# A change to a kernel

A Trainium2 kernel in raw Bass. Each change is traced through the code before it is run; then its result is given, and at the end why.

## The inputs

The reference program's inputs, by name, type and shape:

~~~text
x: float32 [10000, 1024]
src: int32 [5000]
dst: int32 [5000]
L0_gnn_rms_w: float32 [1024]
L0_gnn_W_down: float32 [1024, 256]
L0_gnn_Wl: float32 [256, 256]
L0_gnn_Wr: float32 [256, 256]
L0_gnn_att: float32 [4, 64]
L0_gnn_W_up: float32 [256, 1024]
L0_ffn_w1: float32 [64, 1024]
L0_ffn_b1: float32 [64]
L0_ffn_w2: float32 [1024, 64]
L0_ffn_b2: float32 [1024]
L1_gnn_W: float32 [1024, 1024]
L1_gnn_b: float32 [1024]
L1_ffn_w_gate: int32 [48, 1024]
L1_ffn_w_up: int32 [48, 1024]
L1_ffn_w_down: int32 [1024, 48]
~~~

## The kernel

This version passes the check below. Parts that the changes do not touch are left out, as marked.

~~~python
from contextlib import ExitStack
import concourse.bass as bass
from concourse import mybir
FP32 = mybir.dt.float32
BF16 = mybir.dt.bfloat16
FP16 = mybir.dt.float16
I32 = mybir.dt.int32
ALU = mybir.AluOpType
ACT = mybir.ActivationFunctionType
AX = mybir.AxisListType
RMAX = bass.bass_isa.ReduceOp.absmax
P = 128
N, D, E = 10000, 1024, 5000
HID, HEADS, FFN1, FFN2 = 256, 4, 64, 48
HD = HID // HEADS
KT = D // P
TPB = 4
BLK = TPB * P
NB = -(-N // BLK)
NP = NB * BLK
NT = NP // P
ET = -(-E // P)
EP = ET * P
UPROW = 64
LN_EPS, RMS_EPS, DEN_EPS = 1e-5, 1e-6, 1e-16
SLOPE, QP, MIN_RANGE = 0.2, 127.0, 1e-6
MAGIC = 1.5 * 2.0 ** 23
SKIP = float(2 ** 20)
FAR = -1.0e30
YSCALE, WMAX = 2.0 ** 10, 2.0 ** 12
LEAD = 16
class Chain:
    def __init__(self, eng, sem, base=0):
        self.eng, self.sem, self.base, self.n = eng, sem, base, 0
    def link(self, ins):
        self.n += 1
        ins.then_inc(self.sem, 1)
        self.eng.wait_ge(self.sem, self.base + self.n)
def rsqrt_rest(nc, ch, var, sd, r, tmp):
    ch.link(nc.vector.reciprocal(r, sd))
# ... lines 41 to 44 left out
def build(nc, x, xT, src_row, dst_row, src_col, dst_col, rms_w, W_down, Wl, Wr, att, W_up,
          w1T, b1, w2T, b2, gcnT, gcn_b, w_gateT, w_upT, w_downT, ident_in, out):
    T = nc.dram_tensor("node_rows", [NP, 2 * HID], FP32).ap()
    X1 = nc.dram_tensor("x1_rows", [NP, D], FP32).ap()
    X3 = nc.dram_tensor("x3_rows", [NP, D], FP32).ap()
    HP = nc.dram_tensor("h_rows", [NP, D], FP32).ap()
    DIS_D = nc.dram_tensor("dis_rows", [NP, 1], FP32).ap()
    by_src = nc.dram_tensor("by_src", [EP, 2], FP32).ap()
    sorted_key = [nc.dram_tensor(f"sorted_{n}", [EP, 1], FP32).ap() for n in ("src", "dst")]
    by_dst = nc.dram_tensor("by_dst", [EP, 2], FP32).ap()
    T_half = T.rearrange("n (h c) -> (n h) c", h=2)
    keep = ExitStack()
    used = []
    def maker(ctx):
        def sb(name, shape, dt=FP32):
            return ctx.enter_context(nc.sbuf_tensor(name, shape, dt))
        def ps(name, shape, dt=FP32):
            return ctx.enter_context(nc.psum_tensor(name, shape, dt))
        def sem(name):
            used.append(ctx.enter_context(nc.semaphore(name)))
            return used[-1]
        return sb, ps, sem
    def clear_used():
        with nc.Block() as block:
            @block.sync
            def _(sp):
                numbers = sorted(s.num for s in used)
                assert numbers == list(range(numbers[0], numbers[-1] + 1))
                sp.sem_clear(range(numbers[0], numbers[-1] + 1))
        used.clear()
    def rows(ap, i, b, width):
        return ap[bass.ds(i * (2 * BLK) + b * BLK, BLK), 0:width].rearrange("(j p) d -> p j d", p=P)
# ... lines 77 to 85 stand in the diff
        e127 = sbk("e127", [P, 1])
        scal = sbk("scal", [P, 16])
        w1q = sbk("w1q", [P, KT, FFN1], BF16)
        w2q = sbk("w2q", [FFN1 + 3, D], BF16)
        b1c = sbk("b1c", [FFN1, 2])
        with ExitStack() as ctx:
            sb, ps, sem = maker(ctx)
            SORT_FIRST, SORT_PER, HOT_PER = 4, 3, 5
            SORT_BLOCKS = (ET - SORT_FIRST) // SORT_PER
            assert SORT_BLOCKS % 2 == 0 and HOT_PER * (NB - SORT_BLOCKS) == ET
            scratch = sb("scratch", [P, EP], I32)
            junk = scratch[:, 0:EP // 2].bitcast(BF16)
            junk_act = scratch[:, EP // 2:EP].bitcast(BF16)
            key = [sb(f"key{k}", [P, EP]) for k in range(2)]
            col_int = [sb(f"col_int{k}", [P, ET], I32) for k in range(2)]
# ... lines 101 to 106 left out
            pos = [sb(f"pos{k}", [P, ET], I32) for k in range(2)]
            tri = sb("tri", [P, P])
            iota = sb("iota", [P, P])
            hi_int = sb("hi_int", [P, ET], I32)
            lo_int = sb("lo_int", [P, ET], I32)
# ... lines 112 to 141 left out
            s_chain = sem("project_chain")
# ... lines 143 to 181 left out
            with nc.Block() as block:
                @block.sync
                def _(sp):
                    for s in leads:
                        sp.sem_inc(s, LEAD)
# ... lines 187 to 192 left out
                    for k, (r, c) in enumerate(((src_row, src_col), (dst_row, dst_col))):
                        if k:
                            sp.wait_ge(s_conv, 1)
                        sp.dma_start(scratch[:, :], r.partition_broadcast(P)).then_inc(loaded[k], 16)
# ... lines 197 to 200 left out
                    def part(i, s, sorts, hots, more):
                        b = i * 2 + s
                        if more:
                            sp.wait_ge(s_xt_free, LEAD + b)
                            sp.dma_start(xt[:, 1 - s], xT[:, bass.ds((b + 1) * BLK, BLK)].rearrange(
                                "(k p) n -> p k n", p=P)).then_inc(s_xt[1 - s], 16)
                        sp.wait_ge(s_xb_free, b + 1)
                        sp.dma_start(xb[:, s], rows(x, i, s, D)).then_inc(s_xb[s], 16)
# ... lines 209 to 213 left out
                    with nc.allow_non_contiguous_dma(reason="one value of every node or edge"):
                        sp.dma_start(DIS_D.rearrange("(t p) o -> p (t o)", p=P), dis[:, :]).then_inc(s_end, 16)
                        sp.wait_ge(s_scat, 16 * 2 * ET)
                        for k, table in enumerate((by_src, by_dst)):
                            sp.dma_start(sorted_key[k], table[:, 0:1]).then_inc(s_end, 16)
# ... lines 219 to 221 left out
                def _(pool):
                    nc.gpsimd.memset(tri[:, :], 1.0).then_inc(s_const, 1)
                    nc.gpsimd.memset(e127[:, :], 0.0).then_inc(s_const, 1)
# ... lines 225 to 279 left out
                def _(act):
                    def sign(t):
                        act.wait_ge(s_shift, LEAD + t)
                        nc.scalar.activation(junk_act, key[1][:, :], ACT.Sign, bias=col[:, bass.ds(t, 1), 1:2].rearrange(
                            "p a b -> p (a b)"), scale=-1.0, accum_out=count[1][:, bass.ds(t, 1)]).then_inc(s_sign, 1)
                    def copy_xd(b, s):
                        for m in range(2):
                            act.wait_ge(s_xd, LEAD + b * 2 + m + 1)
                            act.wait_ge(s_lr, LEAD + b * TPB - TPB)
                            nc.scalar.activation(xdT[:, s, m, :], p_xd[:, s, m, :], ACT.Copy).then_inc(s_xde, 1)
                        act.sem_inc(s_xt_free, 1)
# ... lines 291 to 294 left out
                    def part(i, s, sorts, hots, more):
# ... lines 296 to 313 left out
                        act.dma_start(rows(T, i, s, 2 * HID), lr[:, s]).then_inc(s_lrfree[s], 16)
# ... lines 315 to 320 left out
                def _(dve):
# ... lines 322 to 327 left out
                    dve.sem_inc(s_wf, 1)
                    dve.wait_ge(loaded[0], 32)
                    ch.link(nc.vector.tensor_scalar(key[0][:, :], scratch[:, :], 0.25, None, ALU.add))
                    dve.sem_inc(s_conv, 1)
# ... lines 332 to 335 left out
                    dve.sem_inc(s_wc, 1)
# ... lines 337 to 343 left out
                    dve.sem_inc(s_key, 1)
# ... lines 345 to 348 left out
                    dve.sem_inc(s_xb_free, 2)
# ... lines 350 to 354 left out
                    STEPS = 8
                    base = ch.n
                    def rank(t, ch):
# ... lines 358 to 369 left out
                        dve.sem_inc(s_shift, 1)
# ... lines 371 to 375 left out
                    def finish_ranks(ch):
# ... lines 377 to 381 left out
                        dve.sem_inc(s_pos, 1)
# ... lines 383 to 395 left out
                        dve.sem_inc(s_b2, 1)
                    FINISH = 5 + 7 + 5
                    after = base + SORT_BLOCKS * per_sort + FINISH
                    def part(i, s, sorts, hots, more):
# ... lines 400 to 409 left out
                        dve.sem_inc(s_xb_free, 1)
# ... lines 411 to 417 left out
                        dve.sem_inc(s_var, 1)
# ... lines 419 to 423 left out
                        dve.sem_inc(s_r, 1)
                        for u in range(1, sorts):
                            rank(b * SORT_PER + SORT_FIRST + u, ch)
                        if hots:
                            dve.wait_ge(s_hist, LEAD + (b - SORT_BLOCKS) * HOT_PER)
                            for u in range(hots):
                                c1 = bass.ds((b - SORT_BLOCKS) * HOT_PER + u, 1)
                                nc.vector.tensor_scalar(one_lo[:, u, :], iota[:, :], lo[:, c1], None, ALU.is_equal)
                                nc.vector.tensor_scalar(one_hi[:, u, :], iota[:, 0:NT], hi[:, c1], None,
                                                        ALU.is_equal).then_inc(s_hot, 1)
                        assert ch.n == (per_sort if sorts else STEPS), ch.n
                    with dve.Fori(0, SORT_BLOCKS // 2) as i:
                        for s in range(2):
                            part(i, s, SORT_PER, 0, True)
                    ch = Chain(dve, s_chain, base + SORT_BLOCKS * per_sort)
                    finish_ranks(ch)
                    assert ch.n == FINISH, ch.n
                    with dve.Fori(SORT_BLOCKS // 2, NB // 2) as i:
                        for s in range(2):
                            part(i, s, 0, HOT_PER, True)
                    ch = Chain(dve, s_chain, after + (NB - SORT_BLOCKS) * STEPS)
                    dve.wait_ge(s_hist, LEAD + ET + 1)
                    nc.vector.tensor_scalar(deg[:, 0, :], hist[:, :], 1.0, None, ALU.add).then_inc(s_deg, 1)
                    dve.wait_ge(s_dsd, 1)
# ... lines 448 to 645 stand in the diff
            mean1 = sbn("mean1", [P, NT])
            r1 = sbn("r1", [P, NT])
            far1 = sbn("far1", [P, 2, NT])
            hT = sbn("hT", [FFN1, NP])
            hmax = sbn("hmax", [P, NB])
            whi = sbn("whi", [P, KT, D], FP16)
            wlo = sbn("wlo", [P, KT, D], FP16)
            gscale = sbn("gscale", [P, 2])
            with ExitStack() as ctx:
                mix(nc, maker(ctx), T, x, X1, W_up, gcnT, whi, wlo, gscale, ident, mean1, r1, far1)
            with ExitStack() as ctx:
                quant1(nc, maker(ctx), X1, identb, w1q, b1c, scal, mean1, r1, far1, hT, hmax)
            with ExitStack() as ctx:
                conv(nc, maker(ctx), rows, X1, X3, HP, gcn_b, whi, wlo, gscale, w2q, ident, dis, scal, hT, hmax)
        with ExitStack() as ctx:
# ... lines 661 to 666 stand in the diff
            dve.wait_ge(*x_ready(j))
        for h in range(2):
            last = nc.vector.bn_stats(st[:, j, h, :], xs[:, j, h * 512:(h + 1) * 512])
    ch.link(last)
    nc.vector.memset(small[:, 4, :], 0.0)
    for j in range(TPB):
        last = nc.vector.bn_aggr(mv[:, j, :], st[:, j])
    ch.link(last)
    ch.link(nc.vector.tensor_scalar(small[:, 0, :], mv[:, :, 1], LN_EPS, None, ALU.add))
    dve.sem_inc(s_var, 1)
# ... lines 677 to 679 left out
STAT_STEPS = 9
def run_blocks(eng, part, slots):
    with eng.Fori(0, NB // slots - 1) as i:
# ... lines 683 to 686 left out
def block_rows(ap, b, width):
    return ap[bass.ds(b * BLK, BLK), 0:width].rearrange("(j p) d -> p j d", p=P)
def mix(nc, made, T, x, X1, W_up, gcnT, whi, wlo, gscale, ident, mean1, r1, far1):
    sb, ps, sem = made
# ... lines 691 to 693 left out
    g = sb("g", [P, 2, TPB, HID])
# ... lines 695 to 701 left out
    carry = sb("carry_mix", [P, TPB])
# ... lines 703 to 710 left out
    s_chain = sem("mix_chain")
    s_g = [sem(f"g_loaded{s}") for s in range(2)]
# ... lines 713 to 722 left out
    with nc.Block() as block:
        @block.sync
        def _(sp):
            for s in leads:
                sp.sem_inc(s, LEAD)
            sp.dma_start(g[:, 0], block_rows(T, 0, HID)).then_inc(s_g[0], 16)
            sp.dma_start(wu[:, :, :], W_up.rearrange("(k p) n -> p k n", p=P)).then_inc(s_w, 16)
            def part(b, s, left):
                if left:
                    sp.wait_ge(s_t, LEAD + b * 2)
                    sp.dma_start(g[:, 1 - s], block_rows(T, b + 1, HID)).then_inc(s_g[1 - s], 16)
                sp.wait_ge(s_x_free, b + 1)
                sp.dma_start(xb[:, s], block_rows(x, b, D)).then_inc(s_x[s], 16)
            run_blocks(sp, part, 2)
        @block.gpsimd
        def _(pool):
# ... lines 739 to 742 left out
            for k in range(KT):
# ... lines 744 to 748 left out
                nc.gpsimd.tensor_tensor(wlo[:, k, :], wst[:, k, :], whi[:, k, :], ALU.subtract).then_inc(s_pool, 1)
            pool.wait_ge(s_pool, 3 * KT)
        @block.tensor
        def _(pe):
            def turn(b, s, loads):
                pe.wait_ge(s_g[s], loads)
# ... lines 755 to 776 left out
        def _(act):
            def copy(b, s):
                for m in range(2):
                    act.wait_ge(s_t, LEAD + b * 2 + m + 1)
                    act.wait_ge(s_p, LEAD + b * TPB - TPB)
                    nc.scalar.activation(gT[:, s, m, :], p_t[:, m, :], ACT.Copy).then_inc(s_te, 1)
            copy(0, 0)
            def part(b, s, left):
                if left:
                    copy(b + 1, 1 - s)
                act.wait_ge(s_var, b + 1)
                nc.scalar.activation(small[:, 1, :], small[:, 0, :], ACT.Sqrt).then_inc(s_sd, 1)
                act.wait_ge(s_x1, LEAD + b * TPB + TPB)
                act.dma_start(block_rows(X1, b, D), x1[:, s]).then_inc(s_out[s], 16)
# ... lines 791 to 794 left out
        def _(dve):
            dve.sem_inc(s_x_free, 2)
            STEPS = STAT_STEPS + 3
            OFFSET = 3
            def part(b, s, left):
# ... lines 800 to 811 left out
                dve.sem_inc(s_x_free, 1)
# ... lines 813 to 818 left out
                dve.sem_inc(s_var, 1)
# ... lines 820 to 834 left out
            dve.sem_inc(s_gsc, 1)
            assert ch.n == OFFSET
            run_blocks(dve, part, 2)
def quant1(nc, made, X1, identb, w1q, b1c, scal, mean1, r1, far1, hT, hmax):
    sb, ps, sem = made
    SLOTS = 4
# ... lines 841 to 849 left out
    s_chain = sem("quant_chain")
    s_top = sem("top_ready")
    s_topall = sem("top_all")
    s_x = [sem(f"q_x1_loaded{s}") for s in range(SLOTS)]
# ... lines 854 to 862 left out
    with nc.Block() as block:
        @block.sync
        def _(sp):
            for s in leads:
                sp.sem_inc(s, LEAD)
            for s in range(SLOTS - 1):
                sp.dma_start(xb[:, s], block_rows(X1, s, D)).then_inc(s_x[s], 16)
            def part(b, s, left):
                if left >= SLOTS - 1:
                    n = (s - 1) % SLOTS
                    sp.wait_ge(s_x_free, LEAD + b)
                    sp.dma_start(xb[:, n], block_rows(X1, b + SLOTS - 1, D)).then_inc(s_x[n], 16)
            run_blocks(sp, part, SLOTS)
        @block.gpsimd
        def _(pool):
            pool.wait_ge(s_top, 1)
            nc.gpsimd.partition_all_reduce(top[:, :], top[:, :], P, RMAX).then_inc(s_topall, 1)
# ... lines 880 to 891 left out
            def part(b, s, left):
                if left:
                    for j in range(TPB):
                        turn(b + 1, j)
                pe.wait_ge(s_te, LEAD + b * TPB + TPB)
                pe.wait_ge(s_hg, LEAD + b - 1)
                for k in range(KT):
                    last = nc.tensor.matmul(p_h[0:FFN1, s % 2, :], w1q[:, k, :], yT[:, s % 2, k, :], start=(k == 0),
                                            stop=(k == KT - 1))
                last.then_inc(s_h, 1)
            run_blocks(pe, part, SLOTS)
        @block.scalar
        def _(act):
            def copy(b, u):
                act.wait_ge(s_h, LEAD + b - 1)
                for j in range(TPB):
                    act.wait_ge(s_t, LEAD + b * TPB + j + 1)
                    nc.scalar.activation(yT[:, u, :, j * P:(j + 1) * P],
                                         p_t[:, j % 2, :].rearrange("p (k n) -> p k n", k=KT),
                                         ACT.Copy).then_inc(s_te, 1)
            copy(0, 0)
            def part(b, s, left):
                if left:
                    copy(b + 1, (s + 1) % 2)
                act.wait_ge(s_h, LEAD + b + 1)
                nc.scalar.activation(hT[:, bass.ds(b * BLK, BLK)], p_h[0:FFN1, s % 2, :], ACT.Gelu,
                                     bias=b1c[:, 1:2], scale=scal[0:FFN1, 5:6]).then_inc(s_hg, 1)
            run_blocks(act, part, SLOTS)
        @block.vector
        def _(dve):
# ... lines 922 to 927 left out
            nc.vector.tensor_reduce(top[:, :], a[:, :], AX.X, ALU.max).then_inc(s_top, 1)
# ... lines 929 to 936 left out
            base = ch.n
            def quantise(b, slot, loads):
# ... lines 939 to 949 left out
                dve.sem_inc(s_x_free, 1)
# ... lines 951 to 955 left out
            def part(b, s, left):
                if left:
                    quantise(b + 1, (s + 1) % SLOTS, (b - s) * 4 + (32 if s == SLOTS - 1 else 16))
                largest(b)
# ... lines 960 to 963 left out
def conv(nc, made, rows, X1, X3, HP, gcn_b, whi, wlo, gscale, w2q, ident, dis, scal, hT, hmax):
    sb, ps, sem = made
# ... lines 966 to 984 left out
    s_chain = sem("conv_chain")
# ... lines 986 to 1007 left out
    CHAIN = STAT_STEPS + 1
# ... lines 1009 to 1014 left out
    with nc.Block() as block:
        @block.sync
        def _(sp):
            for s in leads:
                sp.sem_inc(s, LEAD)
            sp.dma_start(brow[:, :], gcn_b.partition_broadcast(P)).then_inc(s_w, 16)
# ... lines 1021 to 1024 left out
            def part(i, s, front, _):
                b = i * 2 + s
                if front:
                    sp.wait_ge(s_x3[1 - s], LEAD + (i + s) * 16 * TPB)
                    sp.dma_start(xb[:, 1 - s], rows(X1, i + s, 1 - s, D)).then_inc(s_x[1 - s], 16)
                for j in range(TPB):
                    t = b * TPB + j
                    sp.wait_ge(s_fin, t + 1)
                    sp.dma_start(X3[bass.ds(t * P, P), :], xb[:, s, j, :]).then_inc(s_x3[s], 16)
# ... lines 1034 to 1037 left out
        def _(pool):
            nc.gpsimd.memset(ones[:, :], 1.0).then_inc(s_ones, 1)
            pool.wait_ge(s_top, 1)
            nc.gpsimd.partition_all_reduce(top[:, :], top[:, :], P, RMAX).then_inc(s_topall, 1)
# ... lines 1042 to 1083 left out
        def _(act):
# ... lines 1085 to 1092 left out
            def high(t, u):
                act.wait_ge(s_t, LEAD + t + 1)
                act.wait_ge(s_h, LEAD + t - 1)
                nc.scalar.activation(yhi[:, u, :], p_t[:, :], ACT.Copy).then_inc(s_hi, 1)
# ... lines 1097 to 1100 left out
            def part(i, s, front, _):
                b = i * 2 + s
                for j in range(TPB):
# ... lines 1104 to 1113 left out
                    nc.scalar.activation(hb[:, j, :], hb[:, j, :], ACT.Copy,
                                         scale=dis[:, bass.ds(t, 1)]).then_inc(s_hd, 1)
                    act.wait_ge(s_hd, t + 1)
                    act.dma_start(HP[bass.ds(t * P, P), :], hb[:, j, :]).then_inc(s_hp[j], 16)
# ... lines 1118 to 1121 left out
        def _(dve):
            ch = Chain(dve, s_chain)
            nc.vector.tensor_reduce(top[:, :], hmax[:, :], AX.X, ALU.max).then_inc(s_top, 1)
# ... lines 1125 to 1128 left out
            base = ch.n
# ... lines 1130 to 1148 left out
            def moments(bb, slot, last):
# ... lines 1150 to 1157 left out
                dve.sem_inc(s_var, 1)
# ... lines 1159 to 1164 left out
            def low(t, u):
                dve.wait_ge(s_hi, LEAD + t + 1)
                nc.vector.tensor_tensor(ylo[:, u, :], p_t[:, :], yhi[:, u, :], ALU.subtract).then_inc(s_lo, 1)
# ... lines 1168 to 1192 left out
def edges(nc, made, s_de, s_g, s_sct, X3, HP, DIS_D, by_src, sorted_src, e127):
    sb, ps, sem = made
    KB = sb("KB_e", [P, EP])
    cols = sb("cols_e", [P, 4, ET])
    prev = sb("prev_e", [P, 1 + ET])
    idx = sb("idx_e", [P, 3, ET], I32)
    de = sb("dis_e", [P, ET])
    H = sb("H_e", [P, 4, D])
    X = sb("X_e", [P, 4, D])
    OS = sb("OS_e", [P, 2, D])
    SM = sb("SM_e", [P, 2, 2, P])
    p_o = ps("p_o_e", [P, 2, D])
    s_in = sem("e_loaded")
    s_chain = sem("e_chain")
    s_idx = sem("e_indices")
    s_sm = sem("e_masks")
    s_o = sem("e_sums")
    s_oe = sem("e_sums_copied")
    s_res = sem("e_rows_ready")
    with nc.Block() as block:
        @block.sync
        def _(sp):
            for s in (s_oe, s_res):
                sp.sem_inc(s, LEAD)
            sp.dma_start(KB[:, :], sorted_src[:, 0].partition_broadcast(P)).then_inc(s_in, 16)
            with nc.allow_non_contiguous_dma(reason="one value of every edge"):
                sp.dma_start(cols[:, 0, :], sorted_src.rearrange("(t p) o -> p (t o)", p=P)).then_inc(s_in, 16)
                sp.dma_start(cols[:, 1, :], by_src.rearrange("(t p) o -> p t o", p=P)[:, :, 1]).then_inc(s_in, 16)
                sp.dma_start(cols[:, 2, 0:ET - 1], sorted_src[1:EP - P + 1].rearrange(
                    "(t p) o -> p (t o)", p=P)).then_inc(s_in, 16)
                sp.dma_start(cols[0:P - 1, 2, ET - 1:ET], sorted_src[EP - P + 1:EP]).then_inc(s_in, 16)
                sp.dma_start(cols[P - 1:P, 2, ET - 1:ET], sorted_src[0:1]).then_inc(s_in, 16)
# ... lines 1225 to 1252 left out
        def _(dve):
# ... lines 1254 to 1266 left out
            def masks(t, s):
                kb = KB[:, bass.ds(t * P, P)]
# ... lines 1269 to 1280 left out
        def _(act):
            with act.Fori(0, ET // 4) as i:
                for s in range(4):
                    t = i * 4 + s
                    act.wait_ge(s_o, t + 1)
                    act.wait_ge(s_res, LEAD + t)
                    nc.scalar.activation(OS[:, s % 2, :], p_o[:, s % 2, :], ACT.Copy).then_inc(s_oe, 1)
# ... lines 1288 to 1302 left out
def gated(nc, made, X3, w_gateT, w_upT, w_downT, ident, out):
    sb, ps, sem = made
    M = UPROW + FFN2
    SLOTS = 4
# ... lines 1307 to 1324 left out
    p_o = ps("p_o_g", [P, D])
# ... lines 1326 to 1330 left out
    s_chain = sem("gated_chain")
# ... lines 1332 to 1343 left out
    s_o = sem("g_out_in_psum")
    s_fin = sem("g_out_ready")
    leads = (*s_out, s_t, s_lo, s_hh, s_fin, s_gu)
    CHAIN = STAT_STEPS + 1
# ... lines 1348 to 1355 left out
    with nc.Block() as block:
# ... lines 1357 to 1366 left out
            def part(b, s, left):
                if left >= SLOTS - 1:
                    n = (s - 1) % SLOTS
                    sp.wait_ge(s_out[n], LEAD + (b - s) * 4 + (16 if s else 0))
                    sp.dma_start(xb[:, n], xrows(X3, b + SLOTS - 1)).then_inc(s_x[n], 16)
                sp.wait_ge(s_fin, LEAD + b * TPB + TPB)
                sp.dma_start(xrows(out, b), xb[:, s]).then_inc(s_out[s], 16)
# ... lines 1374 to 1377 left out
        def _(pool):
            nc.gpsimd.memset(wi[:, :, :], 0).then_inc(s_wz, 1)
            pool.wait_ge(s_top, 1)
            nc.gpsimd.partition_all_reduce(top[:, :], top[:, :], P, RMAX).then_inc(s_topall, 1)
# ... lines 1382 to 1409 left out
            def part(b, s, left):
                for j in range(TPB):
                    if left:
                        turn(b * TPB + TPB + j, j)
                    down(b, j, s % 2)
                if left:
                    gate_up(b + 1, (s + 1) % 2)
            run(pe, part)
        @block.scalar
        def _(act):
# ... lines 1420 to 1434 left out
            def front(b, slot):
                for j in range(TPB):
                    high(b, slot % 2, j)
                    if j < 2:
                        norm(b, slot, j + 2)
# ... lines 1440 to 1444 left out
            def part(b, s, left):
                if left:
                    norm(b + 1, (s + 1) % SLOTS, 0)
                    norm(b + 1, (s + 1) % SLOTS, 1)
                act.wait_ge(s_gu, LEAD + b + 1)
                nc.scalar.activation(hh[:, s % 2, :], p_g[0:FFN2, s % 2, :], ACT.Silu,
                                     scale=unscale[0:FFN2, 1:2]).then_inc(s_si, 1)
                if left:
                    front(b + 1, (s + 1) % SLOTS)
                if left > 1:
                    deviation(b + 2, s % 2)
            run(act, part)
        @block.vector
        def _(dve):
# ... lines 1459 to 1495 left out
            base = 2 * CHAIN
# ... lines 1497 to 1515 left out
            base2 = ch.n
# ... lines 1517 to 1567 left out
~~~

## The check

Each version is built for the chip and then run in the instruction-level simulator with its race detector on. The run must end, and the outputs must be finite and agree with the reference within bounds. A version can fail by a data race, a semaphore race, a deadlock, NaN or inf, wrong values, a read of memory that it has not written, or a refusal by the build. The simulator fills memory that was never written with NaN and refuses most reads of bytes that still belong to an earlier tile.

## Change 1, to the kernel above

~~~diff
--- before.py
+++ after.py
@@ -77,9 +77,9 @@
     with keep:
         sbk, _, _ = maker(keep)
         s_scat, s_sct, s_de, *more = [keep.enter_context(nc.semaphore(n)) for n in (
-            "scattered", "rows_scattered", "e_dis", "edge_rows0", "edge_rows1", *(f"e_rows{t}" for t in range(4)),
+            "scattered", "rows_scattered", "e_dis", *(f"edge_rows{t}" for t in range(4)), *(f"e_rows{t}" for t in range(4)),
             *(f"e_scattered{t}" for t in range(4)))]
-        s_gat, s_ge, s_sce = more[0:2], more[2:6], more[6:10]
+        s_gat, s_ge, s_sce = more[0:4], more[4:8], more[8:12]
         ident = sbk("ident", [P, P])
         identb = sbk("identb", [P, P], BF16)
         dis = sbk("dis", [P, NT])
@@ -448,198 +448,7 @@
                     rsqrt_rest(nc, ch, deg[:, 0, :], deg[:, 1, :], dis[:, :], deg[:, 2, :])
                     dve.sem_inc(s_dis, 1)
         with ExitStack() as ctx:
-            sb, ps, sem = maker(ctx)
-            XS = sb("XS", [P, ET, HID])
-            XLD = sb("XLD", [P, ET, HID])
-            KB = sb("KB", [P, EP])
-            a_row = sb("a_row", [P, HID])
-            lg = [sb(f"lg{k}", [HEADS, EP]) for k in range(4)]
-            step = sb("step", [HEADS, EP + 1], BF16)
-            cols = sb("cols", [P, 4, ET])
-            prev = sb("prev", [P, 1 + ET])
-            idx = sb("idx", [P, 4, ET], I32)
-            msg = sb("msg", [P, 2, 2 * HID])
-            lgc = sb("lgc", [P, 2, 2 * HEADS])
-            pw = sb("pw", [P, 3, ET * HEADS])
-            SM = sb("SM", [P, 2, 2, P])
-            OS = sb("OS", [P, 2, HID])
-            p_lg = ps("p_lg", [HEADS, 2, 4, P])
-            p_w = ps("p_w", [P, 3, ET * HEADS])
-            p_o = ps("p_o", [P, 2, 512])
-            s_in = sem("edges_loaded")
-            s_chain = sem("attend_chain")
-            s_idx = sem("attend_indices")
-            s_g = s_gat
-            s_lgc = sem("logits_ready")
-            s_lgt = sem("logits_turned")
-            s_lge = sem("logits_copied")
-            s_dif = sem("shifted_logits")
-            s_exp = sem("exps_ready")
-            s_sc = sem("scans_ready")
-            s_pt = sem("weights_turned")
-            s_v = sem("weighted_rows")
-            s_o = sem("sums_in_psum")
-            s_oe = sem("sums_copied")
-            s_res = sem("rows_ready")
-            NE = ET // 2
-            with nc.Block() as block:
-                @block.sync
-                def _(sp):
-                    for s in (s_lgt, s_lge, s_oe, s_res, s_o):
-                        sp.sem_inc(s, LEAD)
-                    sp.dma_start(KB[:, :], sorted_key[1][:, 0].partition_broadcast(P)).then_inc(s_in, 16)
-                    with nc.allow_non_contiguous_dma(reason="one value of every edge"):
-                        sp.dma_start(cols[:, 0, :], sorted_key[1].rearrange("(t p) o -> p (t o)", p=P)).then_inc(s_in, 16)
-                        sp.dma_start(cols[:, 1, :], by_dst.rearrange("(t p) o -> p t o", p=P)[:, :, 1]).then_inc(s_in, 16)
-                        sp.dma_start(cols[:, 2, 0:ET - 1], sorted_key[1][1:EP - P + 1].rearrange(
-                            "(t p) o -> p (t o)", p=P)).then_inc(s_in, 16)
-                        sp.dma_start(cols[0:P - 1, 2, ET - 1:ET], sorted_key[1][EP - P + 1:EP]).then_inc(s_in, 16)
-                        sp.dma_start(cols[P - 1:P, 2, ET - 1:ET], sorted_key[1][0:1]).then_inc(s_in, 16)
-                    sp.dma_start(a_row[:, :], att.partition_broadcast(P)).then_inc(s_in, 16)
-                @block.gpsimd
-                def _(pool):
-                    pool.wait_ge(s_idx, 1)
-                    for t in range(ET):
-                        s = t % 2
-                        if t >= 2:
-                            pool.wait_ge(s_lgc, t - 1)
-                        nc.gpsimd.indirect_dma_start(XS[:, t, :], None, T_half, bass.IndirectOffsetOnAxis(
-                            ap=idx[:, 1, t:t + 1], axis=0)).then_inc(s_g[s], 16)
-                        nc.gpsimd.indirect_dma_start(XLD[:, t, :], None, T_half, bass.IndirectOffsetOnAxis(
-                            ap=idx[:, 0, t:t + 1], axis=0)).then_inc(s_g[s], 16)
-                        nc.gpsimd.indirect_dma_start(msg[:, s, HID:2 * HID], None, T_half, bass.IndirectOffsetOnAxis(
-                            ap=idx[:, 2, t:t + 1], axis=0)).then_inc(s_g[s], 16)
-                    for t in range(ET):
-                        pool.wait_ge(s_res, LEAD + t + 1)
-                        nc.gpsimd.indirect_dma_start(
-                            T_half, bass.IndirectOffsetOnAxis(ap=idx[:, 3, t:t + 1], axis=0),
-                            XLD[:, t, :], None, bounds_check=2 * NP - 1, oob_is_err=False).then_inc(s_sct, 16)
-                    pool.wait_ge(s_sct, 16 * ET)
-                @block.scalar
-                def _(act):
-                    for k in range(2):
-                        act.wait_ge(s_dif, k + 1)
-                        nc.scalar.activation(lg[k][:, :], lg[k][:, :], ACT.Exp).then_inc(s_exp, 1)
-                    with act.Fori(0, NE) as i:
-                        for s in range(2):
-                            act.wait_ge(s_o, LEAD + i * 2 + s + 1)
-                            act.wait_ge(s_res, LEAD + i * 2 + s)
-                            nc.scalar.activation(OS[:, s, :], p_o[:, s, 0:HID], ACT.Copy).then_inc(s_oe, 1)
-                @block.vector
-                def _(dve):
-                    ch = Chain(dve, s_chain)
-                    dve.wait_ge(s_in, 16 * 7)
-                    ch.link(nc.vector.tensor_scalar(idx[:, 0, :], cols[:, 0, :], 2.0, None, ALU.mult))
-                    ch.link(nc.vector.tensor_scalar(idx[:, 1, :], cols[:, 1, :], 2.0, None, ALU.mult))
-                    ch.link(nc.vector.tensor_scalar(idx[:, 2, :], cols[:, 0, :], 2.0, 1.0, ALU.mult, ALU.add))
-                    dve.sem_inc(s_idx, 1)
-                    ch.link(nc.vector.memset(prev[:, 0:1], -1.0))
-                    ch.link(nc.vector.tensor_copy(prev[:, 1:1 + ET], cols[:, 0, :]))
-                    ch.link(nc.vector.memset(OS[:, :, :], 0.0))
-                    ch.link(nc.vector.tensor_tensor(cols[:, 3, :], cols[:, 0, :], cols[:, 2, :], ALU.is_equal))
-                    ch.link(nc.vector.tensor_scalar(cols[:, 3, :], cols[:, 3, :], SKIP, None, ALU.mult))
-                    ch.link(nc.vector.tensor_tensor(cols[:, 3, :], cols[:, 3, :], cols[:, 0, :], ALU.add))
-                    ch.link(nc.vector.tensor_scalar(idx[:, 3, :], cols[:, 3, :], 2.0, None, ALU.mult))
-                    ch.link(nc.vector.memset(step[:, :], 0.0))
-                    ch.link(nc.vector.tensor_tensor(step[:, 1:EP], KB[0:HEADS, 1:EP], KB[0:HEADS, 0:EP - 1],
-                                                    ALU.is_equal))
-                    ch.link(nc.vector.tensor_scalar(step[:, :], step[:, :], -FAR, FAR, ALU.mult, ALU.add))
-                    base = ch.n
-                    STEPS = 4
-                    with dve.Fori(0, NE) as i:
-                        for s in range(2):
-                            t = i * 2 + s
-                            ch = Chain(dve, s_chain, t * STEPS + base)
-                            dve.wait_ge(s_g[s], i * 48 + 48)
-                            ch.link(nc.vector.tensor_tensor(
-                                msg[:, s, 0:HID], XS[:, bass.ds(t, 1), :].rearrange("p o c -> p (o c)"),
-                                msg[:, s, HID:2 * HID], ALU.add))
-                            ch.link(nc.vector.tensor_tensor(
-                                msg[:, s, HID:2 * HID], XLD[:, bass.ds(t, 1), :].rearrange("p o c -> p (o c)"),
-                                msg[:, s, HID:2 * HID], ALU.add))
-                            ch.link(nc.vector.scalar_tensor_tensor(msg[:, s, :], msg[:, s, :], SLOPE, msg[:, s, :],
-                                                                   ALU.mult, ALU.max))
-                            ch.link(nc.vector.tensor_tensor(
-                                msg[:, s, :].rearrange("p (a c) -> p a c", a=2),
-                                msg[:, s, :].rearrange("p (a c) -> p a c", a=2),
-                                a_row[:, None, :].broadcast_to([P, 2, HID]), ALU.mult))
-                            dve.wait_ge(s_lgt, LEAD + t)
-                            nc.vector.tensor_reduce(lgc[:, s, :], msg[:, s, :].rearrange("p (a c) -> p a c", c=HD),
-                                                    AX.X, ALU.add).then_inc(s_lgc, 1)
-                            if s == 1:
-                                dve.wait_ge(s_lgt, LEAD + t + 1)
-                                for k in range(2):
-                                    last = nc.vector.tensor_copy(
-                                        lg[k][:, bass.ds(i * 2 * P, 2 * P)],
-                                        p_lg[:, k, 0:2, :].rearrange("h a e -> h (a e)"))
-                                last.then_inc(s_lge, 1)
-                    ch = Chain(dve, s_chain, base + STEPS * ET)
-                    dve.wait_ge(s_lge, LEAD + NE)
-                    ch.link(nc.vector.tensor_tensor_scan(lg[2][:, :], step[:, 0:EP], lg[0][:, :], FAR, ALU.add, ALU.max))
-                    ch.link(nc.vector.tensor_tensor_scan(lg[3][:, ::-1], step[:, 1:EP + 1][:, ::-1], lg[0][:, ::-1],
-                                                         FAR, ALU.add, ALU.max))
-                    ch.link(nc.vector.tensor_tensor(lg[2][:, :], lg[2][:, :], lg[3][:, :], ALU.max))
-                    ch.link(nc.vector.tensor_tensor(lg[2][:, :], lg[2][:, :], lg[1][:, :], ALU.max))
-                    for k in range(2):
-                        nc.vector.tensor_tensor(lg[k][:, :], lg[k][:, :], lg[2][:, :],
-                                                ALU.subtract).then_inc(s_dif, 1)
-                    ch.link(nc.vector.tensor_scalar(step[:, :], step[:, :], 0.0, None, ALU.is_ge))
-                    dve.wait_ge(s_exp, 2)
-                    ch.link(nc.vector.tensor_tensor_scan(lg[3][:, :], step[:, 0:EP], lg[0][:, :], 0.0, ALU.mult, ALU.add))
-                    ch.link(nc.vector.tensor_tensor(lg[3][:, :], lg[3][:, :], lg[1][:, :], ALU.add))
-                    ch.link(nc.vector.tensor_scalar(lg[3][:, :], lg[3][:, :], DEN_EPS, None, ALU.add))
-                    ch.link(nc.vector.reciprocal(lg[3][:, :], lg[3][:, :]))
-                    dve.sem_inc(s_sc, 1)
-                    dve.wait_ge(s_pt, 1)
-                    ch.link(nc.vector.tensor_copy(pw[:, :, :], p_w[:, :, :]))
-                    base2 = ch.n + base + STEPS * ET
-                    STEPS2 = 3
-                    def per_head(k, t):
-                        return pw[:, k, bass.ds(t * HEADS, HEADS)].unsqueeze(2).broadcast_to([P, HEADS, HD])
-                    def heads(ap):
-                        return ap.rearrange("p (h c) -> p h c", h=HEADS)
-                    with dve.Fori(0, NE) as i:
-                        for s in range(2):
-                            t = i * 2 + s
-                            ch = Chain(dve, s_chain, t * STEPS2 + base2)
-                            xs = XS[:, bass.ds(t, 1), :].rearrange("p o c -> p (o c)")
-                            xld = XLD[:, bass.ds(t, 1), :].rearrange("p o c -> p (o c)")
-                            kb = KB[:, bass.ds(t * P, P)]
-                            ch.link(nc.vector.tensor_tensor(heads(xs), heads(xs), per_head(0, t), ALU.mult))
-                            dve.wait_ge(s_o, LEAD + t)
-                            nc.vector.tensor_scalar(SM[:, s, 0, :], kb, cols[:, 0, bass.ds(t, 1)], None, ALU.is_equal)
-                            nc.vector.tensor_scalar(SM[:, s, 1, :], kb, prev[:, bass.ds(t, 1)], e127[:, 0:1],
-                                                    ALU.is_equal, ALU.mult).then_inc(s_v, 1)
-                            ch.link(nc.vector.tensor_tensor(heads(xld), heads(xld), per_head(1, t), ALU.mult))
-                            dve.wait_ge(s_oe, LEAD + t + 1)
-                            ch.link(nc.vector.tensor_tensor(xld, xld, OS[:, s, :], ALU.add))
-                            nc.vector.tensor_tensor(heads(xld), heads(xld), per_head(2, t), ALU.mult).then_inc(s_res, 1)
-                @block.tensor
-                def _(pe):
-                    with pe.Fori(0, NE) as i:
-                        for s in range(2):
-                            pe.wait_ge(s_lgc, i * 2 + s + 1)
-                            pe.wait_ge(s_lge, LEAD + i)
-                            for k in range(2):
-                                last = nc.tensor.transpose(p_lg[:, k, s, :], lgc[:, s, k * HEADS:(k + 1) * HEADS],
-                                                           ident[:, :])
-                            last.then_inc(s_lgt, 1)
-                    pe.wait_ge(s_sc, 1)
-                    for t in range(ET):
-                        for j, k in enumerate((0, 1, 3)):
-                            last = nc.tensor.transpose(p_w[:, j, t * HEADS:(t + 1) * HEADS],
-                                                       lg[k][:, t * P:(t + 1) * P], ident[0:HEADS, 0:HEADS])
-                    last.then_inc(s_pt, 1)
-                    with pe.Fori(0, NE) as i:
-                        for s in range(2):
-                            t = i * 2 + s
-                            pe.wait_ge(s_v, t + 1)
-                            nc.tensor.matmul(p_o[:, s, 0:HID], SM[:, s, 0, :],
-                                             XS[:, bass.ds(t, 1), :].rearrange("p o c -> p (o c)"),
-                                             start=True, stop=False)
-                            pe.wait_ge(s_oe, LEAD + t)
-                            nc.tensor.matmul(p_o[:, s, 0:HID], SM[:, s, 1, :], OS[:, 1 - s, :],
-                                             start=False, stop=True).then_inc(s_o, 1)
+            attend(nc, maker(ctx), T, T_half, by_dst, sorted_key[1], att, ident, e127, s_gat, s_sct)
         clear_used()
         with ExitStack() as node_ctx:
             sbn, _, _ = maker(node_ctx)
@@ -661,6 +470,239 @@
             edges(nc, maker(ctx), s_de, s_ge, s_sce, X3, HP, DIS_D, by_src, sorted_key[0], e127)
         with ExitStack() as ctx:
             gated(nc, maker(ctx), X3, w_gateT, w_upT, w_downT, ident, out)
+def attend(nc, made, T, T_half, by_dst, sorted_dst, att, ident, e127, s_g, s_sct):
+    sb, ps, sem = made
+    SLOTS = len(s_g)
+    NE = ET // 2
+    W = HID + HEADS
+    XS = sb("XS", [P, ET, W])
+    XLD = sb("XLD", [P, ET, HID])
+    R = sb("R", [P, SLOTS, 2, 2 * HID])
+    KB = sb("KB", [P, EP])
+    a_row = sb("a_row", [P, HID])
+    lg = [sb(f"lg{k}", [HEADS, EP]) for k in range(2)]
+    step = sb("step", [HEADS, EP + 1], BF16)
+    cols = sb("cols", [P, 4, ET])
+    prev = sb("prev", [P, 1 + ET])
+    idx = sb("idx", [P, 3, ET], I32)
+    msg = sb("msg", [P, 2, 2, HID])
+    lgc = sb("lgc", [P, SLOTS, 2, 2, HEADS])
+    LC = sb("LC", [P, ET, 2, HEADS])
+    PX = sb("PX", [P, ET, 2, HEADS])
+    peak = sb("peak", [P, ET, HEADS])
+    selfden = sb("selfden", [P, ET, HEADS])
+    den = sb("den", [P, 2, HEADS])
+    SM = sb("SM", [P, 2, 2, 2, P])
+    OS = sb("OS", [P, 2, W])
+    p_lg = ps("p_lg", [HEADS, 2, 2, P])
+    p_w = ps("p_w", [P, 2, 512])
+    p_o = ps("p_o", [P, 4, 512])
+    s_in = sem("edge_ends_loaded")
+    s_in2 = sem("targets_loaded")
+    s_chain = sem("attend_chain")
+    s_idx = sem("attend_indices")
+    s_add = sem("messages_ready")
+    s_xc = sem("target_rows_kept")
+    s_lgc = sem("logits_ready")
+    s_lgt = sem("logits_turned")
+    s_lge = sem("logits_copied")
+    s_dif = sem("shifted_logits")
+    s_exp = sem("exps_ready")
+    s_sc = sem("scans_ready")
+    s_pt = sem("peaks_turned")
+    s_v = sem("weighted_rows")
+    s_o = sem("sums_in_psum")
+    s_oe = sem("sums_copied")
+    s_res = sem("rows_ready")
+    def tiles(ap, q):
+        return ap[:, bass.ds(q * 2, 2)]
+    def heads(ap):
+        return ap.rearrange("p a (h c) -> p a h c", h=HEADS)
+    def to_heads(ap):
+        return ap.unsqueeze(3).broadcast_to([P, 2, HEADS, HD])
+    with nc.Block() as block:
+        @block.sync
+        def _(sp):
+            for s in (s_lge, s_oe, s_res, s_o):
+                sp.sem_inc(s, LEAD)
+            with nc.allow_non_contiguous_dma(reason="one value of every edge"):
+                sp.dma_start(cols[:, 0, :], sorted_dst.rearrange("(t p) o -> p (t o)", p=P)).then_inc(s_in, 16)
+                sp.dma_start(cols[:, 1, :], by_dst.rearrange("(t p) o -> p t o", p=P)[:, :, 1]).then_inc(s_in, 16)
+                sp.dma_start(a_row[:, :], att.partition_broadcast(P)).then_inc(s_in2, 16)
+                sp.dma_start(KB[:, :], sorted_dst[:, 0].partition_broadcast(P)).then_inc(s_in2, 16)
+                sp.dma_start(cols[:, 2, 0:ET - 1], sorted_dst[1:EP - P + 1].rearrange(
+                    "(t p) o -> p (t o)", p=P)).then_inc(s_in2, 16)
+                sp.dma_start(cols[0:P - 1, 2, ET - 1:ET], sorted_dst[EP - P + 1:EP]).then_inc(s_in2, 16)
+                sp.dma_start(cols[P - 1:P, 2, ET - 1:ET], sorted_dst[0:1]).then_inc(s_in2, 16)
+        @block.gpsimd
+        def _(pool):
+            pool.wait_ge(s_idx, 1)
+            for q in range(NE):
+                r = q % SLOTS
+                if q >= SLOTS:
+                    pool.wait_ge(s_add, q - SLOTS + 1)
+                    pool.wait_ge(s_xc, q - SLOTS + 1)
+                for u in range(2):
+                    t = q * 2 + u
+                    nc.gpsimd.indirect_dma_start(XS[:, t, 0:HID], None, T_half, bass.IndirectOffsetOnAxis(
+                        ap=idx[:, 1, t:t + 1], axis=0)).then_inc(s_g[r], 16)
+                    nc.gpsimd.indirect_dma_start(R[:, r, u, :], None, T, bass.IndirectOffsetOnAxis(
+                        ap=idx[:, 0, t:t + 1], axis=0)).then_inc(s_g[r], 16)
+            for t in range(ET):
+                if t % 2 == 0:
+                    pool.wait_ge(s_res, LEAD + t // 2 + 1)
+                nc.gpsimd.indirect_dma_start(
+                    T_half, bass.IndirectOffsetOnAxis(ap=idx[:, 2, t:t + 1], axis=0),
+                    XLD[:, t, :], None, bounds_check=2 * NP - 1, oob_is_err=False).then_inc(s_sct, 16)
+            pool.wait_ge(s_sct, 16 * ET)
+        @block.scalar
+        def _(act):
+            with act.Fori(0, NE // SLOTS) as i:
+                for r in range(SLOTS):
+                    q = i * SLOTS + r
+                    act.wait_ge(s_g[r], i * 64 + 64)
+                    nc.scalar.activation(tiles(XLD, q), R[:, r, :, 0:HID], ACT.Copy).then_inc(s_xc, 1)
+                    act.wait_ge(s_lgc, q + 1)
+                    nc.scalar.activation(tiles(LC, q), lgc[:, r], ACT.Copy)
+                    act.wait_ge(s_lgt, q + 1)
+                    nc.scalar.activation(lg[0][:, bass.ds(q * 2 * P, 2 * P)],
+                                         p_lg[:, r % 2].rearrange("h a e -> h (a e)"), ACT.Copy).then_inc(s_lge, 1)
+            act.wait_ge(s_dif, 1)
+            nc.scalar.activation(PX[:, :, :, :], LC[:, :, :, :], ACT.Exp).then_inc(s_exp, 1)
+            with act.Fori(0, NE // 2) as i:
+                for s in range(4):
+                    t = i * 4 + s
+                    act.wait_ge(s_o, LEAD + t + 1)
+                    nc.scalar.activation(OS[:, s % 2, :], p_o[:, s, 0:W], ACT.Copy).then_inc(s_oe, 1)
+        @block.vector
+        def _(dve):
+            ch = Chain(dve, s_chain)
+            dve.wait_ge(s_in, 32)
+            nc.vector.tensor_copy(idx[:, 0, :], cols[:, 0, :])
+            ch.link(nc.vector.tensor_scalar(idx[:, 1, :], cols[:, 1, :], 2.0, None, ALU.mult))
+            dve.sem_inc(s_idx, 1)
+            ch.link(nc.vector.memset(prev[:, 0:1], 0.0))
+            ch.link(nc.vector.tensor_scalar(prev[:, 1:1 + ET], cols[:, 0, :], 1.0, None, ALU.add))
+            ch.link(nc.vector.tensor_scalar(prev[:, :], prev[:, :], e127[:, 0:1], -1.0, ALU.mult, ALU.add))
+            ch.link(nc.vector.memset(OS[:, :, :], 0.0))
+            dve.wait_ge(s_in2, 16 * 5)
+            ch.link(nc.vector.tensor_tensor(cols[:, 3, :], cols[:, 0, :], cols[:, 2, :], ALU.is_equal))
+            ch.link(nc.vector.tensor_scalar(cols[:, 3, :], cols[:, 3, :], SKIP, None, ALU.mult))
+            ch.link(nc.vector.tensor_tensor(cols[:, 3, :], cols[:, 3, :], cols[:, 0, :], ALU.add))
+            ch.link(nc.vector.tensor_scalar(idx[:, 2, :], cols[:, 3, :], 2.0, None, ALU.mult))
+            ch.link(nc.vector.memset(step[:, :], 0.0))
+            ch.link(nc.vector.tensor_tensor(step[:, 1:EP], KB[0:HEADS, 1:EP], KB[0:HEADS, 0:EP - 1], ALU.is_equal))
+            ch.link(nc.vector.tensor_scalar(step[:, :], step[:, :], -FAR, FAR, ALU.mult, ALU.add))
+            base = ch.n
+            STEPS = 4
+            with dve.Fori(0, NE // SLOTS) as i:
+                for r in range(SLOTS):
+                    q = i * SLOTS + r
+                    ch = Chain(dve, s_chain, q * STEPS + base)
+                    dve.wait_ge(s_g[r], i * 64 + 64)
+                    nc.vector.tensor_tensor(msg[:, :, 0, :], tiles(XS, q)[:, :, 0:HID], R[:, r, :, HID:2 * HID],
+                                            ALU.add)
+                    ch.link(nc.vector.tensor_tensor(msg[:, :, 1, :], R[:, r, :, 0:HID], R[:, r, :, HID:2 * HID],
+                                                    ALU.add))
+                    dve.sem_inc(s_add, 1)
+                    ch.link(nc.vector.scalar_tensor_tensor(msg[:, :, :, :], msg[:, :, :, :], SLOPE, msg[:, :, :, :],
+                                                           ALU.mult, ALU.max))
+                    ch.link(nc.vector.tensor_tensor(
+                        msg[:, :, :, :].rearrange("p a k c -> p (a k) c"),
+                        msg[:, :, :, :].rearrange("p a k c -> p (a k) c"),
+                        a_row[:, None, :].broadcast_to([P, 4, HID]), ALU.mult))
+                    dve.wait_ge(s_lge, LEAD + q - SLOTS + 1)
+                    ch.link(nc.vector.tensor_reduce(
+                        lgc[:, r].rearrange("p a k h -> p (a k h)"),
+                        msg[:, :, :, :].rearrange("p a k (h c) -> p (a k h) c", c=HD), AX.X, ALU.add))
+                    dve.sem_inc(s_lgc, 1)
+            ch = Chain(dve, s_chain, base + STEPS * NE)
+            dve.wait_ge(s_lge, LEAD + NE)
+            ch.link(nc.vector.tensor_tensor_scan(lg[1][:, :], step[:, 0:EP], lg[0][:, :], FAR, ALU.add, ALU.max))
+            dve.sem_inc(s_sc, 1)
+            nc.vector.tensor_tensor_scan(lg[0][:, ::-1], step[:, 1:EP + 1][:, ::-1], lg[0][:, ::-1],
+                                         FAR, ALU.add, ALU.max).then_inc(s_sc, 1)
+            dve.wait_ge(s_pt, 2)
+            def turned(k):
+                return p_w[:, k, 0:ET * HEADS].rearrange("p (t h) -> p t h", h=HEADS)
+            ch.link(nc.vector.tensor_copy(peak[:, :, :], turned(0)))
+            ch.link(nc.vector.tensor_tensor(peak[:, :, :], peak[:, :, :], turned(1), ALU.max))
+            ch.link(nc.vector.tensor_tensor(peak[:, :, :], peak[:, :, :], LC[:, :, 1, :], ALU.max))
+            for k in range(2):
+                last = nc.vector.tensor_tensor(LC[:, :, k, :], LC[:, :, k, :], peak[:, :, :], ALU.subtract)
+            last.then_inc(s_dif, 1)
+            dve.wait_ge(s_exp, 1)
+            nc.vector.tensor_copy(XS[:, :, HID:W], PX[:, :, 0, :])
+            ch.link(nc.vector.tensor_scalar(selfden[:, :, :], PX[:, :, 1, :], DEN_EPS, None, ALU.add))
+            def front(q, s):
+                xs = heads(tiles(XS, q)[:, :, 0:HID])
+                xld = heads(tiles(XLD, q))
+                nc.vector.tensor_tensor(xs, xs, to_heads(tiles(PX, q)[:, :, 0, :]), ALU.mult)
+                kb = KB[:, bass.ds(q * 2 * P, 2 * P)].rearrange("p (a e) -> p a e", a=2)
+                dve.wait_ge(s_o, LEAD + q * 2 - 2)
+                nc.vector.tensor_tensor(SM[:, s, 0], kb, cols[:, 0, bass.ds(q * 2, 2)].unsqueeze(2).broadcast_to(
+                    [P, 2, P]), ALU.is_equal)
+                nc.vector.tensor_tensor(SM[:, s, 1], kb, prev[:, bass.ds(q * 2, 2)].unsqueeze(2).broadcast_to(
+                    [P, 2, P]), ALU.is_equal).then_inc(s_v, 1)
+                nc.vector.tensor_tensor(xld, xld, to_heads(tiles(PX, q)[:, :, 1, :]), ALU.mult)
+            STEPS2 = 2
+            base2 = base + STEPS * NE + ch.n
+            def back(q, s):
+                ch = Chain(dve, s_chain, q * STEPS2 + base2)
+                xld = heads(tiles(XLD, q))
+                sums = p_o[:, 2 * s:2 * s + 2, 0:HID]
+                dve.wait_ge(s_o, LEAD + q * 2 + 2)
+                nc.vector.tensor_tensor(den[:, :, :], tiles(selfden, q), p_o[:, 2 * s:2 * s + 2, HID:W], ALU.add)
+                ch.link(nc.vector.tensor_tensor(tiles(XLD, q), tiles(XLD, q), sums, ALU.add))
+                ch.link(nc.vector.reciprocal(den[:, :, :], den[:, :, :]))
+                nc.vector.tensor_tensor(xld, xld, to_heads(den[:, :, :]), ALU.mult).then_inc(s_res, 1)
+            front(0, 0)
+            with dve.Fori(0, NE // 2 - 1) as i:
+                for s in range(2):
+                    front(i * 2 + s + 1, 1 - s)
+                    back(i * 2 + s, s)
+            front(NE - 1, 1)
+            back(NE - 2, 0)
+            back(NE - 1, 1)
+        @block.tensor
+        def _(pe):
+            with pe.Fori(0, NE // SLOTS) as i:
+                for r in range(SLOTS):
+                    q = i * SLOTS + r
+                    pe.wait_ge(s_lgc, q + 1)
+                    pe.wait_ge(s_lge, LEAD + q - 1)
+                    for u in range(2):
+                        last = nc.tensor.transpose(p_lg[:, r % 2, u, :], lgc[:, r, u, 0, :], ident[:, :])
+                    last.then_inc(s_lgt, 1)
+            for k in range(2):
+                pe.wait_ge(s_sc, k + 1)
+                for t in range(ET):
+                    last = nc.tensor.transpose(p_w[:, k, t * HEADS:(t + 1) * HEADS],
+                                               lg[1 - k][:, t * P:(t + 1) * P], ident[0:HEADS, 0:HEADS])
+                last.then_inc(s_pt, 1)
+            def within(t, s):
+                nc.tensor.matmul(p_o[:, s, 0:W], SM[:, s // 2, 0, s % 2, :],
+                                 XS[:, bass.ds(t, 1), :].rearrange("p o c -> p (o c)"), start=True, stop=False)
+            def carry(t, s):
+                pe.wait_ge(s_oe, LEAD + t)
+                nc.tensor.matmul(p_o[:, s, 0:W], SM[:, s // 2, 1, s % 2, :], OS[:, 1 - s % 2, :],
+                                 start=False, stop=True).then_inc(s_o, 1)
+            def part(q, s, more):
+                for u in range(2):
+                    carry(q * 2 + u, 2 * s + u)
+                    if more:
+                        if u == 0:
+                            pe.wait_ge(s_v, q + 2)
+                            pe.wait_ge(s_res, LEAD + q)
+                        within(q * 2 + 2 + u, 2 - 2 * s + u)
+            pe.wait_ge(s_v, 1)
+            within(0, 0)
+            within(1, 1)
+            with pe.Fori(0, NE // 2 - 1) as i:
+                for s in range(2):
+                    part(i * 2 + s, s, True)
+            part(NE - 2, 0, True)
+            part(NE - 1, 1, False)
 def block_stats(nc, ch, xs, st, mv, small, s_var, s_sd, want, dve, x_ready=None):
     for j in range(TPB):
         if x_ready is not None:
~~~

### Trace

1. Hunks in diff order.
 - Keep semaphores: `s_gat` grows from 2 to 4, and the slices become `more[0:4], more[4:8], more[8:12]`.
 - The inline attention block is replaced by `attend(...)`.
 - New SBUF: XS with 260 columns, R in 4 slots, LC, PX, peak, selfden, den, and wider SM and OS. lg falls from 4 to 2 tensors.
 - New PSUM: `p_lg [4,2,2,128]`, `p_w [P,2,512]`, `p_o [P,4,512]`.
 - Gathers now work in pairs of tiles. ACT takes over the XLD, LC and lg copies. Denominators come out of the matmul in columns HID:W. The second phase has `front`/`back` on DVE and `within`/`carry` on PE.

2. Names and sizes. The keep list has 3+4+4+4 names, so the slices fit.
 - ET=40, NE=20, SLOTS=4, giving 5 loop trips.
 - SBUF per partition: XS 41600, XLD 40960, R 16384, KB 20480, lg 40960, step 10242, and about 17 KB for the rest. That is about 187 KB plus about 4 KB kept, well under 208 KiB.
 - PSUM is 1+2+4=7 banks. It fits.

3. Loads. `s_in` gets two DMAs (32) and `s_in2` five (80), matching both waits. `idx[:,0]` and `idx[:,1]` are complete before `s_idx`. `idx[:,2]` is complete long before the first `s_res`. Each is written before its first use.

4. Gather ring. Each q adds 4*16=64 to `s_g[r]`.
 - q=0 waits 64; q=4 (i=1) waits 128; q=19 (i=4, r=3) waits 320.
 - Could q=4 overwrite R slot 0 while it is being read? The pool waits `s_add >= 1` and `s_xc >= 1`. The first comes after both DVE adds, the second after ACT's XLD copy. Both consumers have also seen the earlier 64, so the semaphore wait is unambiguous. Closed.

5. First DVE loop. Four links per q match STEPS=4. The unlinked first add precedes a linked one on the same FIFO engine.
 - lgc slot 0 is rewritten at q=4 after `LEAD+1`, hence after lg copy 0, the LC copy before it and transpose 0.
 - `base2` is base+80+5; the five links are the scan, three peak operations and selfden. This agrees.

6. Meaning of the first phase. msg k=0 is source first half plus target second half; k=1 is both target halves. These match the old terms. The forward scan writes lg[1], and the backward scan in place on lg[0] starts after the forward one is linked. PE turns `lg[1-k]` after `s_sc >= k+1`. The maximum covers both directions and self.

7. prev. The first column gives (0)*e127-1=-1; the others give (key+1)*e127-1. If e127 is one at partition 127 (its fill is left out, though the old mask used it alike), only that row matches. The mask equals the old one.

8. Second phase, order of accumulation. t=0: `within(0,0)`, then `carry` reads OS[1], zeroed earlier and ordered by `s_v`.
 - part(q) at q=5: carry(10) needs `s_oe` LEAD+10. Then `s_v >= 7` and `s_res >= LEAD+5` release within(12) into bank 0, last held by tile 8. back(4) and copy 8 are finished. Closed.
 - Last: part(19) issues carry(38) and carry(39), then back(19) at LEAD+40. There is no cycle.

9. Is the XLD product from front(0) finished before back(0)? back(0) waits LEAD+2, which needs carry(1), queued behind `s_v >= 2` from front(1). That increment follows front(0)'s XLD product in the FIFO. Later pairs are covered by links in the intervening `back`. For den, back(19) writes after back(18)'s reader only by DVE queue order. It is a write after a read in a strict FIFO, not a read of fresh data.

10. PSUM bank of p_lg. One partition holds 2*2*128*4=2048 bytes, exactly one bank. Thus `p_lg[:, 0]` and `p_lg[:, 1]` are halves of one bank, on the same first quadrant. Can PE write one half while ACT reads the other?
 - PE at q: `pe.wait_ge(s_lge, LEAD + q - 1)` asks only for copies 0..q-2. At q=1 the bar is LEAD, already met.
 - The other wait, `s_lgc >= 2`, comes from DVE. Its guard at q=1 is `LEAD-2`, so DVE may run ahead of ACT.
 - ACT copy 0 waits `s_lgt >= 1`. Transpose 1 follows transpose 0 on PE with nothing tying it to copy 0. At q=10 the same gap exists between copy 9 and transpose 10.
 - The old code asked for `LEAD + i` before writing, so every previous copy was complete.
 The Trainium skill's PSUM page says that a TensorE write and a ScalarE read on one bank and quadrant collide even on disjoint columns. The suspicion stands: the bytes are separate, but the bank is shared and unordered.

11. p_o readers. At `s_o = LEAD+2q+2`, ACT copies tile 2q+1 from bank 2s+1 (`p_o[:, s, 0:W]`), while DVE in `back` reads banks 2s and 2s+1 for den and sums after the same wait. Nothing orders these two reads. The Trainium skill's PSUM page counts reads against reads as collisions. The old DVE code read OS after `s_oe` instead. This is a second bank overlap, of read kind.

12. Remaining operands. The multiplies in `front` and `back` use free dims 2,4,64 and at most one PSUM input each; PSUM writes come only from PE, in fp32. No GPSIMD instruction touches PSUM. den and XLD feed `s_res`, and each pair's scatter waits for `LEAD + t//2 + 1`. Nothing further is found.

13. Weighing. Counts, values and byte-level orders all close. The remaining faults are PSUM bank overlaps: p_lg's PE write beside an ACT read is met first, and the p_o double read comes later. Whether the p_lg overlap occurs in time depends on the schedule, since DVE's work per pair is long, but no semaphore forbids it. The forecast is a bank conflict reported as a data race, with real uncertainty because the byte ranges are disjoint.

Verdict before the run: it fails with a data race (chance of passing: 45 in 100).

### Result

The version failed with a data race.

~~~text
PsumBankConflict: PSUM bank conflict (core 0): PE WRITE(p_lg) and the earlier Activation READ(p_lg) both use PSUM bank 0, partitions 0-31, and nothing orders them: the earlier instruction is Activation instruction #204 and engine PE is only synchronized with Activation instructions through #201.
Prior Instruction I-2525 : ACT Activation out=[dt.float32@lg0_set:R[Activation_tmp_2523][[5120, 4], [1, 256]]] in=[dt.float32@p_lg_set:[[512, 4], [1, 256]], 0, 1, 0] func=ActivationFunctionType.Copy  update:S[logits_copied]++1
Current Instruction I-3032 :  PE Matmult wait:S[logits_copied]>=R[PE_tmp_3029] out=[dt.float32@p_lg_set+256:[[512, 4], [1, 128]]] in=[dt.float32@ident_set:[[128, 128], [1, 128]], dt.float32@lgc_set+16:[[64, 128], [1, 4]]] start_tensor_calc=True stop_tensor_calc=True is_transpose=True tile_size=(128, 32) tile_position=(0, 0) 
~~~

## Trying a fix

Step 10 found it: the transpose at `p_lg_set+256` is ordered only through Activation #201, while copy #204 reads the same bank 0 and nothing orders the two. The halves need separate banks; one is free and keeps the overlap. Step 11's `p_o` double read is mended too: `back` must wait for `s_oe`.

~~~diff
--- before.py
+++ after.py
@@ -495,5 +495,5 @@
     SM = sb("SM", [P, 2, 2, 2, P])
     OS = sb("OS", [P, 2, W])
-    p_lg = ps("p_lg", [HEADS, 2, 2, P])
+    p_lg = ps("p_lg", [HEADS, 2, 4, P])
     p_w = ps("p_w", [P, 2, 512])
     p_o = ps("p_o", [P, 4, 512])
@@ -567,5 +567,5 @@
                     act.wait_ge(s_lgt, q + 1)
                     nc.scalar.activation(lg[0][:, bass.ds(q * 2 * P, 2 * P)],
-                                         p_lg[:, r % 2].rearrange("h a e -> h (a e)"), ACT.Copy).then_inc(s_lge, 1)
+                                         p_lg[:, r % 2, 0:2].rearrange("h a e -> h (a e)"), ACT.Copy).then_inc(s_lge, 1)
             act.wait_ge(s_dif, 1)
             nc.scalar.activation(PX[:, :, :, :], LC[:, :, :, :], ACT.Exp).then_inc(s_exp, 1)
@@ -652,5 +652,5 @@
                 xld = heads(tiles(XLD, q))
                 sums = p_o[:, 2 * s:2 * s + 2, 0:HID]
-                dve.wait_ge(s_o, LEAD + q * 2 + 2)
+                dve.wait_ge(s_oe, LEAD + q * 2 + 2)
                 nc.vector.tensor_tensor(den[:, :, :], tiles(selfden, q), p_o[:, 2 * s:2 * s + 2, HID:W], ALU.add)
                 ch.link(nc.vector.tensor_tensor(tiles(XLD, q), tiles(XLD, q), sums, ALU.add))
~~~

Each half of `p_lg` now fills a bank, and `LEAD + q - 1` covers the copy two pairs back, the last reader of that bank. PSUM becomes 2+2+4, exactly 8 banks. `back` reads after both copies, which themselves follow `s_o`; no copy waits for `back` of its own pair, so no cycle arises. The remaining risk is a same-engine hazard among the unlinked DVE writes, hidden so far. Chance of passing: 82 in 100.

The patched version failed with a data race.

~~~text
RaceCondition: Single-core race (core 0)
WRITE(den) without proper synchronization with prior op READ(den) which is DVE instruction #992, but this WRITE is only synchronized with DVE instructions through #991.
Prior Instruction I-3001 : DVE TensorTensor wait:S[attend_chain]>=135 out=[dt.float32@XLD_set+9216:[[10240, 128], [1, 512]]] in=[dt.float32@XLD_set+9216:[[10240, 128], [1, 512]], dt.float32@den_set:[[8, 128], [1, 8], [0, 64]]] op=AluOpType.mult  update:S[rows_ready]++1
Current Instruction I-3003 : DVE TensorTensor wait:S[sums_copied]>=56 out=[dt.float32@den_set:[[8, 128], [1, 8]]] in=[dt.float32@selfden_set+152:[[160, 128], [1, 8]], dt.float32@p_o_set+1280:[[2048, 128], [512, 2], [1, 4]]] op=AluOpType.add 
~~~

### A second try, on top of the first

The bank conflict is gone, and another fault that it hid now shows. The wait `sums_copied>=56` is LEAD + 19 * 2 + 2, so the write of `den` is in back(19). DVE #992 is back(18)'s last multiply, which reads `den` and increments `rows_ready`; the link at 135 and all before it cover only #991. In earlier pairs PE's wait for `s_res` at `LEAD + q`, ahead of carry(2q+1), leads through ACT's copy back to DVE. `part(NE - 1, 1, False)` has no such wait, and no front stands between the last two `back` calls. Step 9 trusted queue order. The change's single `den` sets this off. A wait in `back` for `s_res` at `LEAD + q` supplies the order; earlier pairs have it already.

~~~diff
--- before.py
+++ after.py
@@ -653,4 +653,5 @@
                 sums = p_o[:, 2 * s:2 * s + 2, 0:HID]
                 dve.wait_ge(s_oe, LEAD + q * 2 + 2)
+                dve.wait_ge(s_res, LEAD + q)
                 nc.vector.tensor_tensor(den[:, :, :], tiles(selfden, q), p_o[:, 2 * s:2 * s + 2, HID:W], ALU.add)
                 ch.link(nc.vector.tensor_tensor(tiles(XLD, q), tiles(XLD, q), sums, ALU.add))
~~~

For q=19 the wait asks for 35, reached exactly when back(18)'s multiply completes, so the read of `den` precedes the write. At q=0 the lead of 16 suffices. Each wait counts only increments issued earlier on DVE, so it cannot deadlock. The race stood in the last `back`, so little of this phase remains unchecked; what may still hide lies in the scatter or the phases after it, which the change leaves alone. Chance of passing: 88 in 100.

The patched version passed the check.

The run confirms the patches to `p_lg` and `den`; the version was not run on a chip. It cures the reported faults. `back` gives up its `p_o` reads beside the copy of its pair's second tile. That hunk was never tested alone, so it is not proven. The new wait binds in back(19) alone. "Each wait counts only increments issued earlier on DVE" is false: the sync engine's lead of 16 counts too. The second try's "which the change leaves alone" is false of the scatter: the change gave it another index row and another wait on `s_res`.

## Why change 1 failed

The first rule is bank by quadrant, not bytes, as the message and the Trainium skill's PSUM page have it. Before the change each half filled a bank, and PE's wait `LEAD + i` covered all earlier copies. The page measured a TensorE write against a ScalarE read on a chip: overlapping in time, they raise an error and the read mostly returns wrong data. A chip would be harmed whenever the transpose and the copy overlap.

The second rule is that the check wants a wait or an explicit drain between a read and a later write of the same bytes even when both are on DVE; queue order alone is not taken. The kernel before the change kept its reciprocals in `lg[3]`, written once for all edges through linked instructions, so it had no `den` rewritten for each pair. No measurement shown bears on whether a chip would be harmed by the write of `den`.

The trace in hindsight. The forecast was right, and step 10 decided it. The result settles the doubt in step 13 whether disjoint bytes would excuse the overlap: they do not. Step 11's second fault, the DVE reads of `p_o` beside ACT's copy, was not run to a report. The code supports it for bank 2s+1, and the patched version lacks it, because `back` now waits `s_oe >= LEAD + q * 2 + 2`.

Step 9 saw that only queue order stood between back(18)'s read of `den` and back(19)'s write, and passed it as safe. The check did not: with the bank conflict gone, it reported exactly that pair. The closing words of steps 12 and 13, that nothing further is found and only bank overlaps remain, fall with it. Step 7 rested on the left-out fill of `e127`.

To carry over. When a PSUM double buffer is shrunk or its wait is relaxed by one turn, compute each half's bytes against the 2 KiB bank and check that the wait covers every other engine's access to that bank and quadrant, not merely to the same half. When a small buffer is reused on one engine, look for the wait behind each reuse, above all in the last turns peeled off a loop, where another engine's wait may be missing.
